# A change to a kernel

A Trainium2 kernel in raw Bass. Each change is traced through the code before it is run; then its result is given, and at the end why.

## The inputs

The reference program's inputs, by name, type and shape:

~~~text
x: float32 [384, 1024]
src: int32 [6528]
dst: int32 [6528]
edge_type_5: int32 [6528]
L0_gnn_edge_type_weights: float32 [4]
L0_gnn_wq: float32 [1024, 1024]
L0_gnn_bq: float32 [1024]
L0_gnn_wk: float32 [1024, 1024]
L0_gnn_bk: float32 [1024]
L0_gnn_wv: float32 [1024, 1024]
L0_gnn_bv: float32 [1024]
L0_gnn_wiq: float32 [1024, 1024]
L0_gnn_biq: float32 [1024]
L0_gnn_wik: float32 [1024, 1024]
L0_gnn_bik: float32 [1024]
L0_gnn_wiv: float32 [1024, 1024]
L0_gnn_biv: float32 [1024]
L0_gnn_wo: float32 [1024, 1024]
L0_gnn_bo: float32 [1024]
L0_ffn_clip_x: float32 [1]
L0_ffn_clip_down: float32 [1]
L0_ffn_w_gate: float32 [352, 1024]
L0_ffn_w_up: float32 [352, 1024]
L0_ffn_w_down: float32 [1024, 352]
~~~

## The kernel

This version passes the check below. Parts that the changes do not touch are left out, as marked.

~~~python
from contextlib import ExitStack
import concourse.bass as bass
from concourse import mybir
F32 = mybir.dt.float32
F32R = mybir.dt.float32r
BF16 = mybir.dt.bfloat16
F16 = mybir.dt.float16
I32 = mybir.dt.int32
ALU = mybir.AluOpType
ACT = mybir.ActivationFunctionType
X_AXIS = mybir.AxisListType.X
AXES = (X_AXIS, mybir.AxisListType.XY)
P = 128
N = 384
NT = N // P
C = 1024
KT = C // P
D = 64
HC = C // 2
E = 6528
EPS = 7
EC = 8 * EPS
ONE_HOT = (7, 6)
I_F = 352
I_TILES = [(0, P), (P, P), (2 * P, I_F - 2 * P)]
IT = len(I_TILES)
RING = 4
STAGE = 2
PIECES = [slice(q * C // 4, (q + 1) * C // 4) for q in range(4)]
CV, CIV, CQ, CK, CPAIR, CO = 0, 8, 16, 24, 32, 48
# ... lines 31 to 36 stand in the diff
SCALE = 1.0 / D ** 0.5
# ... lines 38 to 44 stand in the diff
        def sem(name):
            return ctx.enter_context(nc.semaphore(name))
        X = sb("X", [P, NT, C], F32)
        XT = [sb(f"XT{i}", [P, KT, N], F32R) for i in range(2)]
        AT = [sb(f"AT{i}", [P, KT, N], F32R) for i in range(2)]
        QT = [sb(f"QT{i}", [P, KT, N], F32R) for i in range(2)]
        V2 = sb("V2", [P, NT, C], F32)
        stage = sb("stage", [P, STAGE, C], F32)
        ring = [sb(f"ring{i}", [P, RING, C], F32R) for i in range(2)]
        scratch = sb("scratch", [P, 3 * NT * N], F32)
# ... lines 55 to 59 left out
        guT = sb("guT", [P, KT, 2 * I_F], BF16)
        wdT = sb("wdT", [P, IT, C], BF16)
        ident = sb("ident", [P, P], F32)
        wide = sb("wide", [P, 5 * P], BF16)
        tri = sb("tri", [P, P], BF16)
        iota = sb("iota", [P, N], F16)
# ... lines 66 to 73 stand in the diff
        diag = sb("diag", [P, P], BF16)
        ew = sb("ew", [P, 8, 4], F32)
        clip = sb("clip", [P, 4, 2], F32)
        stats = sb("stats", [P, NT, 2, 6], F32)
# ... lines 78 to 87 stand in the diff
        PROJ, TPOSE, OUT = 0, 2, 1
        def score_bank(p, h, m):
# ... lines 90 to 108 stand in the diff
        at += IT * N // 2
        xq = [area.bitcast(BF16).rearrange("p (t c) -> p t c", t=NT)
              for area in (stage[:, 1, 0:NT * HC // 2], scratch[:, at:at + NT * HC // 2])]
# ... lines 112 to 119 stand in the diff
                return [ring[i][:, c, :] for i in range(2)]
            area, at_c = (QT, (c - RING) * C) if c < 7 else (AT, 0)
# ... lines 122 to 124 left out
        stage_in = [sem(f"stage_in{i}") for i in range(STAGE)]
        w_high = sem("w_high")
        w_low = sem("w_low")
        w_used = sem("w_used")
        x_in = [sem(f"x_in{i}") for i in range(NT)]
        edges_in = sem("edges_in")
        small_in = sem("small_in")
        bc_in = sem("bc_in")
        bo_added = sem("bo_added")
        consts = sem("consts")
# ... lines 135 to 138 left out
        y_ready = sem("y_ready")
        t_full = sem("t_full")
        t_high = sem("t_high")
        t_low = sem("t_low")
# ... lines 143 to 157 stand in the diff
        s_full = [sem(f"s_full{h}") for h in range(2)]
        s_seen = sem("s_seen")
# ... lines 160 to 170 left out
        ds_turned = sem("ds_turned")
# ... lines 172 to 184 left out
        scales_ready = sem("scales_ready")
        gu_full = sem("gu_full")
        sig_ready = sem("sig_ready")
# ... lines 188 to 195 left out
        class Chain:
            def __init__(self, eng, s):
                self.eng, self.sem, self.n = eng, s, 0
            def link(self, ins):
                ins.then_inc(self.sem, 1)
                self.n = self.n + 1
            def join(self):
                self.eng.wait_ge(self.sem, self.n)
            def step(self, ins):
                self.link(ins)
                self.join()
        block = ctx.enter_context(nc.Block())
        @block.sync
        def _(sp):
# ... lines 210 to 226 stand in the diff
            def chunks(first, last):
                with sp.Fori(first // 2, last // 2) as i:
# ... lines 229 to 258 stand in the diff
            chunks(38, CHUNKS)
            sp.wait_ge(dsc_out, 16)
            sp.wait_ge(w_low, CHUNKS - 1)
            sp.dma_start(ds_bc, down_scale_row.rearrange("(a n) -> a n", a=1).to_broadcast([P, C])
                         ).then_inc(dsbc_in, 16)
            for m in range(NT):
                for hf in range(2):
                    cs = slice(hf * HC, (hf + 1) * HC)
# ... lines 267 to 270 left out
        def _(pool):
# ... lines 272 to 277 left out
            ins.then_inc(consts, 1)
            pool.wait_ge(consts, 5)
            pool.affine_select(out=ident[:, :], in_=ident[:, :], compare_op=ALU.not_equal, fill=1.0,
                               base=0, pattern=[[-1, P]], channel_multiplier=1).then_inc(consts, 1)
            pool.affine_select(out=wide[:, 2 * P:3 * P], in_=wide[:, 2 * P:3 * P], compare_op=ALU.not_equal,
                               fill=1.0, base=0, pattern=[[-1, P]], channel_multiplier=1).then_inc(consts, 1)
            pool.affine_select(out=tri[:, :], in_=tri[:, :], compare_op=ALU.is_ge,
                               fill=0.0, base=-1, pattern=[[1, P]], channel_multiplier=-1).then_inc(consts, 1)
# ... lines 286 to 291 stand in the diff
                    ins = pool.tensor_tensor(ring[1][:, slot, piece], stage[:, slot % STAGE, piece],
                                             ring[0][:, slot, piece].bitcast(F32), ALU.subtract)
# ... lines 294 to 309 stand in the diff
                pool.wait_ge(w_high, c + 1)
                high, low_part = wo_chunk(c - CO)
                pool.tensor_tensor(low_part, stage[:, c % STAGE, :], high.bitcast(F32), ALU.subtract).then_inc(w_low, 1)
            def pair_v(u):
                for h, r in enumerate(ROWS):
                    if u:
                        pool.wait_ge(o_full, 2 * u + h - 1)
                    pool.tensor_copy(VA[h][:, :, r], V2[:, :, u * P + h * D:u * P + h * D + D]).then_inc(vp_high, 1)
# ... lines 318 to 335 left out
            for t in range(0, 2 * NT, 2):
                pool.wait_ge(d_scaled, t + 1)
                pool.tensor_tensor(X[:, t // 2, 0:HC], X[:, t // 2, 0:HC], V2[:, t // 2, 0:HC], ALU.add
                                   ).then_inc(y_out[0], 1)
# ... lines 340 to 355 stand in the diff
                act.wait_ge(w_used, c + 1)
                act.activation(ring[0][:, slot, :], stage[:, slot % STAGE, :], ACT.Copy).then_inc(w_high, 1)
            def spare_high(c):
                act.wait_ge(stage_in[c % STAGE], 16 * (c // 2 + 1))
                act.wait_ge(w_used, RING + (CO if c == CHUNKS - 1 else CO - 1))
                act.activation(wo_chunk(c - CO)[0], stage[:, c % STAGE, :], ACT.Copy).then_inc(w_high, 1)
            def t_take(tau, bank, dst):
                act.wait_ge(t_full, tau + 1)
                act.activation(dst, PS[:, bank, 0:N], ACT.Copy).then_inc(t_high, 1)
            for m in range(NT):
                act.wait_ge(var_ready, m + 1)
# ... lines 367 to 372 stand in the diff
                with act.Fori(0, 2) as i:
                    for j in range(4):
                        high(2 * i + ((chunk0 + AHEAD + j) // 2), 4 * i + (chunk0 + AHEAD + j), (j + AHEAD) % RING)
                        act.wait_ge(w_used, 4 * i + (RING + chunk0 + j + 1))
                        act.activation(dst[0][:, bass.ds(4 * i + j, 1), :].rearrange("p k n -> p (k n)"),
# ... lines 378 to 401 stand in the diff
            act.activation(clip[:, 1, :], clip[:, 0, :], ACT.Exp, scale=-1.0).then_inc(soft_in, 1)
            early(QT, CQ, BIAS_Q)
            early(AT, CK, BIAS_K)
            def q_high(t):
                act.wait_ge(w_used, 2 * t + (RING + CPAIR + 1))
                act.activation(Q2[t % 2][0][:, :], PS[:, PROJ, 0:N], ACT.Identity,
                               bias=bias[:, BIAS_IQ + t:BIAS_IQ + t + 1]).then_inc(proj_high, 1)
# ... lines 409 to 484 left out
            for hf in range(2):
                for m in range(NT):
                    half = V2[:, m, hf * HC:(hf + 1) * HC]
                    act.activation(half, half, ACT.Copy, scale=rs[:, 5, m:m + 1]).then_inc(t_ready, 1)
            for k in range(KT // 2):
                act.wait_ge(xqt_full, k + 1)
                act.activation(xqT[:, 2 * k:2 * k + 2, :], xq_ps(k % 2), ACT.Copy).then_inc(xqt_evac, 1)
            act.wait_ge(scales_ready, 1)
# ... lines 493 to 499 stand in the diff
                               scale=gmx[0:iw, 12:13]).then_inc(ht_ready, 1)
            act.wait_ge(dsbc_in, 16)
            act.activation(ds_bc, ds_bc, ACT.Copy, scale=gmx[:, 10:11]).then_inc(ds_scaled, 1)
        @block.tensor
# ... lines 504 to 516 stand in the diff
                                    skip_group_check=True)
                return ins
            def begin(c, a):
                pe.wait_ge(w_low, c + 1)
                if a is not None:
                    pe.wait_ge(proj_low, a + 1)
            def part(slot, bank, src, ks, after=None, turned=False):
                w = [ring[i][:, slot, :].rearrange("p (k o) -> p k o", k=KT) for i in range(2)]
                for k in ks:
                    if turned:
                        pe.wait_ge(t_low, k + 3)
                    ins = passes(PS[:, PROJ + bank, 0:N], [w[i][:, k, :] for i in range(2)],
                                 [src[i][:, k, :] for i in range(2)], k == 0, k == KT - 1)
                    if after and k < KT - 1:
                        after(k)
                return ins
            def finish(ins):
                ins.then_inc(w_used, 1)
# ... lines 535 to 575 stand in the diff
                pe.wait_ge(oh_ready, e + 1)
                for s in range(NT):
                    ins = pe.matmul(PS[:, ACC + s, 0:N], onehot[:, slot, 0, s * P:(s + 1) * P],
                                    onehot[:, slot, 1, :], start=False, stop=False, skip_group_check=True)
                ins.then_inc(oh_used, 1)
            with pe.Fori(0, 2) as i:
# ... lines 582 to 589 stand in the diff
                                skip_group_check=True)
            ins.then_inc(code_full, 1)
# ... lines 592 to 599 stand in the diff
                        for h, r in enumerate(ROWS):
                            ins = pe.matmul(PS[:, score_bank(p, h, m), 0:N], Q2[p % 2][a][r, m * P:(m + 1) * P],
# ... lines 602 to 695 left out
            output(1, 0, (3,))
# ... lines 697 to 705 stand in the diff
                    pe.wait_ge(red_t, 3 * n + i + 1)
                    ins = pe.transpose(PS[0:1, row, i * P:(i + 1) * P], gmx[:, 4 * n + i:4 * n + i + 1], ident[:, :])
# ... lines 708 to 711 left out
                pe.matmul(PS[:, all_rows, 0:1], ones[:, :], gmx[0:1, 8:9], start=True, stop=True).then_inc(red_b, 1)
# ... lines 713 to 750 left out
        def _(dve):
# ... lines 752 to 761 stand in the diff
                chain.join()
                chain.step(dve.bn_aggr(mv[:, m, :], stats[:, m, :, :].rearrange("p a b -> p (a b)")))
                dve.tensor_scalar(rs[:, 0, m:m + 1], mv[:, m, 1:2], LN_EPS, None, ALU.add).then_inc(var_ready, 1)
            def norm(n, m):
                v, root, inv, two = (rs[:, c, m:m + 1] for c in range(4))
                dve.wait_ge(root_ready, NT * n + m + 1)
                chain.step(dve.reciprocal(inv, root))
                chain.step(dve.scalar_tensor_tensor(two, inv, v, root, ALU.mult, ALU.add))
                chain.step(dve.tensor_scalar(two, two, 0.5, None, ALU.mult))
# ... lines 771 to 864 stand in the diff
                    dve.wait_ge(oh_used, before + (min(s, ONE_HOT[1] - 1) + 1 + EPS))
                    dve.tensor_scalar(onehot[:, s, 0, :], iota[:, :], ecol[:, SRC, bass.ds(e, 1)],
                                      ecol[:, VAL, bass.ds(e, 1)], ALU.is_equal, ALU.mult)
                    dve.tensor_scalar(onehot[:, s, 1, :], iota[:, :], ecol[:, DST, bass.ds(e, 1)],
                                      None, ALU.is_equal).then_inc(oh_ready, 1)
# ... lines 870 to 982 left out
            for m in range(NT):
# ... lines 984 to 1011 left out
                chain.step(dve.reciprocal(inv, rs[:, 3, m:m + 1]))
                dve.tensor_tensor(gmx[:, m:m + 1], over[:, m:m + 1], inv, ALU.mult).then_inc(red_t, 1)
# ... lines 1014 to 1020 stand in the diff
            for hf in range(2):
                for m in range(NT):
                    dve.wait_ge(t_ready, NT * hf + m + 1)
                    round_off(V2[:, m, hf * HC:(hf + 1) * HC], xq[hf][:, m, :]).then_inc(xq_ready, 1)
# ... lines 1025 to 1037 stand in the diff
            greatest(1)
            dve.reciprocal(gmx[:, 12:13], gmx[:, 10:11]).then_inc(h_scale, 1)
            for i, (_, iw) in enumerate(I_TILES):
                dve.wait_ge(ht_ready, i + 1)
                round_off(hid[0:iw, i, :], hq[0:iw, i, :]).then_inc(hq_ready, 1)
            dve.wait_ge(hq_ready, IT)
# ... lines 1044 to 1053 left out
def layout(x, src, dst, edge_type_5, L0_gnn_edge_type_weights, L0_gnn_wq, L0_gnn_bq, L0_gnn_wk, L0_gnn_bk,
# ... lines 1055 to 1067 left out
    edge = [np.concatenate([np.asarray(a, np.int32), np.full(EC * P - E, f, np.int32)]).reshape(EC, P)
            for a, f in ((src, -1), (dst, -1), (edge_type_5, 1))]
    return {
# ... lines 1071 to 1077 stand in the diff
                                    ).reshape(2 * IT, P, C),
        "w_down": np.asarray(L0_ffn_w_down).reshape(KT, P, I_F),
    }
def kernel(**inputs):
    import numpy as np
    import concourse.bacc as bacc
    from concourse.bass_utils import run_bass_kernel_spmd
    nc = bacc.Bacc("TRN2", target_bir_lowering=False, num_devices=1)
# ... lines 1086 to 1094 stand in the diff
~~~

## The check

Each version is built for the chip and then run in the instruction-level simulator with its race detector on. The run must end, and the outputs must be finite and agree with the reference within bounds. A version can fail by a data race, a semaphore race, a deadlock, NaN or inf, wrong values, a read of memory that it has not written, or a refusal by the build. The simulator fills memory that was never written with NaN and refuses most reads of bytes that still belong to an earlier tile. The race detector takes semaphore waits and drains, with what follows from them, as order. Queue order serves between TensorE's matmuls and transposes, except in the row-tile case below; on another engine it does not order a compute instruction's write after an earlier compute instruction's read, whatever the distance. It also counts as data races, when nothing orders them, two engines on one PSUM bank and 32-partition quadrant, reads included; two matmuls from different row tiles of one tiling mode into one bank and quadrant; and two Pool instructions in which different Q7 cores both read or both write the same 16 partitions, the cores being counted from each operand's start partition. A wait on an engine's compute instruction covers its earlier compute instructions. Most reads of SBUF or PSUM bytes last written under another tensor's name are refused, padding included.

## Change 1, to the kernel above

~~~diff
--- before.py
+++ after.py
@@ -31,6 +31,8 @@
 CHUNKS = 56
 AHEAD = 2
 MAGIC = 1.5 * 2.0 ** 23
+HALF = 1536.0
+HALF_BITS = 0x6600
 NO_EDGE = -1e30
 QMAX = 127.0
 LN_EPS = 1e-5
@@ -38,7 +40,7 @@
 BIAS_V, BIAS_Q, BIAS_K, BIAS_IQ, BIAS_IK, BIAS_IV = (KT * i for i in range(6))
 CODE_LOW = -108
 def gnn_ffn(nc, x, weights, biases, bias_o, edge_cols, edge_rows, edge_w, clips,
-            w_gate_up, w_down, key_rows, down_scale_row, out):
+            w_gate_up, w_down, down_scale_row, out):
     with ExitStack() as ctx:
         def sb(name, shape, dt):
             return ctx.enter_context(nc.sbuf_tensor(name, shape, dt))
@@ -66,8 +68,13 @@
         ones = sb("ones", [1, P], F32)
         bias = sb("bias", [P, 6 * KT], F32)
         edges = sb("edges", [P, 3, EC], I32)
-        edge_row = sb("edge_row", [EC, 2, P], I32)
-        key_row = sb("key_row", [EC, P], F32)
+        erow = sb("erow", [2 * EC, P], I32)
+        rows = sb("rows", [2 * EC, P], F16)
+        sel = sb("sel", [2 * EC, EC], F16)
+        later = sb("later", [P, 8, P], BF16)
+        turner = sb("turner", [P, P], F16)
+        minus = sb("minus", [P, 1], F32)
+        fsc = sb("fsc", [P, 3, 2 * 4, 2], F32)
         ecol = sb("ecol", [P, 8, EC], F32)
         code_e = sb("code_e", [P, EC], I32)
         dup = sb("dup", [P, EC], F32)
@@ -78,10 +85,9 @@
         mv = sb("mv", [P, NT, 2], F32)
         rs = sb("rs", [P, 6, NT], F32)
         smx = sb("smx", [P, 4, 2 * NT], F32)
-        wsc = sb("wsc", [P, 3, 2 * IT], F32)
+        wsc = sb("wsc", [P, 2, 4], F32)
         kinds = sb("kinds", [P, 4], F32)
-        dsc = sb("dsc", [P, 4, KT], F32)
-        ds_row = key_row[0:KT, :]
+        ds_row = sb("ds_row", [KT, P], F32)
         gmx = sb("gmx", [P, 13], F32)
         nmean = sb("nmean", [P, NT], F32)
         PS = ctx.enter_context(nc.psum_tensor("PS", [P, 8, HC], F32))
@@ -90,19 +96,19 @@
             return 2 + h * NT + m if p < 7 else 2 + (2 * m + h) % 4
         def turn_bank(p, h, m):
             return 2 + h * NT + m if p < 7 else 2 + (h * NT + m) % 4
-        ACC = 4
-        INNER_V = (7, 6, 0)
-        key_bc = scratch[:, 0:2 * EPS * P].rearrange("p (b e j) -> p b e j", b=2, e=EPS)
-        same = scratch[:, 2 * EPS * P:2 * EPS * P + EPS * P // 2].bitcast(BF16).rearrange("p (e j) -> p e j", e=EPS)
+        ACC = 5
+        INNER_V = ((7, 6, 5), (0, 1, 4))
+        KEYS = 4
         onehot = scratch[:, 0:EPS * N].bitcast(BF16).rearrange("p (e s n) -> p e s n", e=EPS, s=2)
         gu_in = [V2[:, 0:2, HC:C], scratch[:, 0:C].rearrange("p (b c) -> p b c", b=2), V2[:, 0:2, 0:HC]]
         dn_in = [V2[:, 2, HC:HC + I_F], scratch[:, C:C + I_F], V2[:, 2, 0:I_F]]
-        at = 2 * EPS * P + EPS * P // 2
-        gu_q = scratch[:, at:at + C // 2].bitcast(BF16).rearrange("p (b c) -> p b c", b=2)
-        dn_q = scratch[:, at + C // 2:at + C // 2 + I_F // 2].bitcast(BF16)
+        gu_half = [a.bitcast(F16).rearrange("p b (c two) -> p b c two", two=2)[:, :, :, 0] for a in gu_in]
+        dn_half = [a.bitcast(F16).rearrange("p (c two) -> p c two", two=2)[:, :, 0] for a in dn_in]
+        FFN_BUF = (2, 0, 1, 2, 0, 1, 0, 1)
+        FFN_LANDED = (32, 32, 32, 48, 64, 64, 96, 80)
         SM = [scratch[:, h * NT * N:(h + 1) * NT * N].rearrange("p (t n) -> p t n", t=NT) for h in range(2)]
         mask = scratch[:, 2 * NT * N:3 * NT * N].rearrange("p (t n) -> p t n", t=NT)
-        bo_bc = guT[:, :, :].rearrange("p k i -> p (k i)")[:, 0:2 * C].bitcast(F32)
+        bo_bc = scratch[:, C + I_F:2 * C + I_F]
         at = KT * N // 2
         xqT = scratch[:, 0:at].bitcast(BF16).rearrange("p (k n) -> p k n", k=KT)
         hq = scratch[:, at:at + IT * N // 2].bitcast(BF16).rearrange("p (i n) -> p i n", i=IT)
@@ -112,8 +118,8 @@
         ds_bc = stage[:, 0, :]
         sig, hid = V2[:, :, 0:N], V2[:, :, HC:HC + N]
         iota_i = scratch[:, 3 * C:3 * C + N].bitcast(I32)
-        gu_ps = PS[:, 2, :].bitcast(BF16).rearrange("p (k i) -> p k i", k=KT)
-        dn_ps = PS[:, 3, :].bitcast(BF16)[:, 0:IT * P].rearrange("p (i o) -> p i o", i=IT)
+        gu_ps = PS[:, 2, :].bitcast(F16).rearrange("p (k i) -> p k i", k=KT)
+        dn_ps = PS[:, 3, :].bitcast(F16)[:, 0:IT * P].rearrange("p (i o) -> p i o", i=IT)
         WO, GATE, UP, DOWN, RED = ((0, 6), (7, 4), (5, 2)), (0, 1, 2), (3, 6, 7), (0, 1, 2, 3, 6, 7), ((1, 3), (4, 5))
         def wo_chunk(c):
             if c < RING:
@@ -143,15 +149,18 @@
         proj_high = sem("proj_high")
         proj_low = sem("proj_low")
         acc_free = sem("acc_free")
-        keys_made = sem("keys_made")
-        keys_out = sem("keys_out")
-        key_in = [sem(f"key_in{i}") for i in range(2)]
+        rows_ready = sem("rows_ready")
+        cols_ready = sem("cols_ready")
+        code_ready = sem("code_ready")
+        pool_chain = sem("pool_chain")
+        key_full = sem("key_full")
         key_used = sem("key_used")
         oh_ready = sem("oh_ready")
         oh_used = sem("oh_used")
         diag_ready = sem("diag_ready")
         code_full = sem("code_full")
-        ffn_in = [sem(f"ffn_in{i}") for i in range(2)]
+        ffn_in = [sem(f"ffn_in{i}") for i in range(3)]
+        iv_full = sem("iv_full")
         ffn_q = sem("ffn_q")
         ffn_full = sem("ffn_full")
         ffn_evac = sem("ffn_evac")
@@ -210,17 +219,17 @@
             def load(c, slot):
                 sp.dma_start(stage[:, slot, :], weights[bass.ds(c, 1), :, :].rearrange("c p n -> p (c n)")
                              ).then_inc(stage_in[slot], 16)
-            def load_ffn(i, j):
-                slot = j % 2
-                sp.wait_ge(ffn_q, 4 * i + (j + 1))
-                buf = 2 if i == 0 and slot == 1 else slot
+            def load_ffn(s, turned):
+                if turned:
+                    sp.wait_ge(ffn_full, turned)
+                i, j = s // 4, s % 4
+                buf = FFN_BUF[s]
                 if j < IT:
-                    sp.dma_start(gu_in[buf], w_gate_up[bass.ds(IT * i + j, 1), :, :].rearrange(
-                        "s p (b n) -> p (s b) n", b=2)
-                                 ).then_inc(ffn_in[slot], 16)
-                sp.dma_start(dn_in[buf], w_down[bass.ds(4 * i + j, 1), :, :].rearrange("s p n -> p (s n)")
-                             ).then_inc(ffn_in[slot], 16)
-            for t in (0, 2):
+                    sp.dma_start(gu_in[buf], w_gate_up[IT * i + j:IT * i + j + 1, :, :].rearrange(
+                        "s p (b n) -> p (s b) n", b=2)).then_inc(ffn_in[buf], 16)
+                sp.dma_start(dn_in[buf], w_down[s:s + 1, :, :].rearrange("s p n -> p (s n)")
+                             ).then_inc(ffn_in[buf], 16)
+            for t in range(NT):
                 sp.dma_start(X[:, t, :], x[t * P:(t + 1) * P, :]).then_inc(x_in[t], 16)
             for c in range(STAGE):
                 load(c, c)
@@ -229,30 +238,30 @@
                     for j in range(2):
                         sp.wait_ge(w_low, 2 * i + (j - 1))
                         load(2 * i + j, j)
-            chunks(2, 4)
-            sp.wait_ge(keys_made, 1)
-            sp.dma_start(key_rows, key_row[:, :]).then_inc(keys_out, 16)
-            sp.wait_ge(keys_out, 16)
-            def keys_and_chunks(first, last):
-                with sp.Fori(first, last) as i:
-                    for j in range(2):
-                        sp.wait_ge(key_used, 2 * i + (j + 1))
-                        sp.dma_start(key_bc[:, j, :, :], key_rows[bass.ds((2 * i + j) * EPS, EPS), :].unsqueeze(0)
-                                     .to_broadcast([P, EPS, P])).then_inc(key_in[j], 16)
-                        sp.wait_ge(w_low, 2 * i + (j + 3))
-                        load(2 * i + (j + 4), j)
-            keys_and_chunks(0, 2)
+            def next_chunk(c):
+                sp.wait_ge(w_low, c - 1)
+                load(c, c % STAGE)
+            next_chunk(2)
             sp.wait_ge(t_full, KT)
             load_ffn(0, 0)
-            keys_and_chunks(2, 3)
-            load_ffn(0, 1)
-            keys_and_chunks(3, 4)
-            for s in range(2, 8):
-                sp.wait_ge(w_low, s + 9)
-                load(s + 10, s % STAGE)
-                if s == 5:
-                    sp.wait_ge(key_used, 8 + 2)
-                load_ffn(s // 4, s % 4)
+            next_chunk(3)
+            load_ffn(1, 0)
+            next_chunk(4)
+            load_ffn(2, 0)
+            for c in range(5, 10):
+                next_chunk(c)
+            load_ffn(3, 1)
+            next_chunk(10)
+            load_ffn(4, 2)
+            next_chunk(11)
+            load_ffn(5, 3)
+            next_chunk(12)
+            next_chunk(13)
+            load_ffn(6, 5)
+            next_chunk(14)
+            load_ffn(7, 6)
+            for c in range(15, 18):
+                next_chunk(c)
             chunks(18, 38)
             sp.wait_ge(ds_made, 1)
             sp.dma_start(down_scale_row.rearrange("(s p) -> s p", p=P), ds_row[:, :]).then_inc(dsc_out, 16)
@@ -286,6 +295,33 @@
             pool.iota(iota_i, pattern=[[1, N]], base=0, channel_multiplier=0).then_inc(consts, 1)
             pool.iota(code_e[:, :], pattern=[[4, EC]], base=CODE_LOW + 127,
                       channel_multiplier=0).then_inc(consts, 1)
+            pool.memset(minus[:, :], -HALF)
+            pool.memset(gmx[:, 4:4 + IT], 0.0)
+            pool.memset(fsc[:, :, :, :], 1.0)
+            pool.memset(turner[:, :], 0.0).then_inc(consts, 1)
+            pool.memset(sel[:, :], 0.0).then_inc(consts, 1)
+            pool.wait_ge(consts, 12)
+            pool.affine_select(out=turner[:, :], in_=turner[:, :], compare_op=ALU.not_equal, fill=1.0,
+                               base=0, pattern=[[-1, P]], channel_multiplier=1).then_inc(consts, 1)
+            chain = Chain(pool, pool_chain)
+            chain.step(pool.affine_select(out=sel[:, :], in_=sel[:, :], compare_op=ALU.not_equal, fill=float(N),
+                                          base=0, pattern=[[-1, EC]], channel_multiplier=1))
+            pool.affine_select(out=sel[:, :], in_=sel[:, :], compare_op=ALU.not_equal, fill=1.0,
+                               base=-EC, pattern=[[-1, EC]], channel_multiplier=1).then_inc(rows_ready, 1)
+            SRC, DST, KEY, TYP, NEG, VAL = range(6)
+            pool.wait_ge(edges_in, 2 * 16)
+            pool.tensor_copy(rows[:, :], erow[:, :]).then_inc(rows_ready, 1)
+            chain.link(pool.tensor_copy(ecol[:, SRC, :], edges[:, 0, :]))
+            chain.link(pool.tensor_copy(ecol[:, DST, :], edges[:, 1, :]))
+            chain.step(pool.tensor_scalar(ecol[:, TYP, :], edges[:, 2, :], 4.0, -1.0, ALU.min, ALU.add))
+            chain.link(pool.tensor_scalar(ecol[:, KEY, :], ecol[:, SRC, :], float(N), None, ALU.mult))
+            chain.step(pool.tensor_scalar(ecol[:, NEG, :], ecol[:, TYP, :], 0.0, 4.0, ALU.is_lt, ALU.mult))
+            chain.link(pool.tensor_tensor(ecol[:, KEY, :], ecol[:, KEY, :], ecol[:, DST, :], ALU.add))
+            chain.step(pool.tensor_tensor(ecol[:, TYP, :], ecol[:, TYP, :], ecol[:, NEG, :], ALU.add))
+            chain.step(pool.tensor_scalar(ecol[:, TYP, :], ecol[:, TYP, :], 0.25, 1.0, ALU.mult, ALU.add))
+            pool.wait_ge(code_ready, 1)
+            pool.tensor_tensor(ecol[:, VAL, :], ecol[:, TYP, :], code_e[:, :].bitcast(F32), ALU.mult
+                               ).then_inc(cols_ready, 1)
             def low(c, slot):
                 pool.wait_ge(w_high, c + 1)
                 for piece in PIECES:
@@ -294,16 +330,17 @@
                 ins.then_inc(w_low, 1)
             for c in range(CIV):
                 low(c, c % RING)
-                if c == 2:
-                    pool.wait_ge(bc_in, 16)
-                    pool.wait_ge(y_ready, NT)
-                if c >= 2:
-                    m, hf = (c - 2) // 2, c % 2
+            pool.wait_ge(bc_in, 16)
+            pool.wait_ge(y_ready, NT)
+            for c in range(CIV, CIV + 8):
+                low(c, c % RING)
+                if c < CIV + 2 * NT:
+                    m, hf = (c - CIV) // 2, c % 2
                     cs = slice(hf * HC, (hf + 1) * HC)
                     pool.tensor_tensor(X[:, m, cs], X[:, m, cs], bo_bc[:, cs], ALU.add).then_inc(bo_added, 1)
-            with pool.Fori(0, 6) as i:
+            with pool.Fori(0, 4) as i:
                 for j in range(4):
-                    low(4 * i + (CIV + j), j)
+                    low(4 * i + (CQ + j), j)
             for c in range(CPAIR, CPAIR + 4):
                 low(c, c % RING)
             def spare_low(c):
@@ -340,16 +377,14 @@
         @block.scalar
         def _(act):
             chain = Chain(act, act_chain)
-            act.dma_start(X[:, 1, :], x[P:2 * P, :]).then_inc(x_in[1], 16)
-            act.dma_start(edge_row[:, :, :], edge_rows).then_inc(edges_in, 16)
             act.dma_start(edges[:, :, :], edge_cols).then_inc(edges_in, 16)
+            act.dma_start(erow[:, :], edge_rows).then_inc(edges_in, 16)
             act.dma_start(bias[:, :], biases).then_inc(small_in, 16)
             act.dma_start(ew[:, 0, :], edge_w.rearrange("(a n) -> a n", a=1).to_broadcast([P, 4])
                           ).then_inc(small_in, 16)
             act.dma_start(clip[:, 0, :], clips.rearrange("(a n) -> a n", a=1).to_broadcast([P, 2])
                           ).then_inc(small_in, 16)
-            act.dma_start(bo_bc, bias_o.rearrange("(a n) -> a n", a=1).to_broadcast([P, C])).then_inc(bc_in, 16)
-            act.wait_ge(consts, 10)
+            act.wait_ge(consts, 13)
             chain.step(act.activation(rs[:, 4, :], kinds[:, 0:NT], ACT.Sqrt))
             def high(c2, c, slot):
                 act.wait_ge(stage_in[slot % STAGE], 16 * (c2 + 1))
@@ -367,6 +402,9 @@
                 act.activation(rs[:, 1, m:m + 1], rs[:, 0, m:m + 1], ACT.Sqrt).then_inc(root_ready, 1)
                 if m < AHEAD:
                     high(0, m, m)
+                if m == 1:
+                    act.dma_start(bo_bc, bias_o.rearrange("(a n) -> a n", a=1).to_broadcast([P, C])
+                                  ).then_inc(bc_in, 16)
             for k in range(KT):
                 t_take(k, k, XT[0][:, k, :])
             def early(dst, chunk0, bias0):
@@ -378,24 +416,37 @@
                                        PS[:, PROJ + j % 2, 0:N], ACT.Identity,
                                        bias=bias[:, bass.ds(4 * i + (bias0 + j), 1)]).then_inc(proj_high, 1)
             act.wait_ge(small_in, 3 * 16)
-            early(AT, CV, BIAS_V)
-            act.wait_ge(bo_added, 2 * NT)
-            with act.Fori(0, 2) as i:
-                for j in range(4):
-                    high(2 * i + ((CIV + AHEAD + j) // 2), 4 * i + (CIV + AHEAD + j), (j + AHEAD) % RING)
-                    if j == 3:
-                        act.wait_ge(w_used, 4 * i + (RING + CIV + 4))
-                        act.wait_ge(ffn_q, 4 * i + (4 + 2))
-                        for m in range(NT):
-                            act.activation(V2[:, m, bass.ds(i * HC, HC)], PS[:, INNER_V[m], :], ACT.Copy
-                                           ).then_inc(acc_free, 1)
-                    act.wait_ge(ffn_full, 4 * i + (j + 1))
-                    if j < IT:
-                        i0, iw = I_TILES[j]
-                        act.activation(guT[:, :, bass.ds(I_F * i + i0, iw)], gu_ps[:, :, 0:iw], ACT.Copy)
-                    for t, (_, iw) in enumerate(I_TILES):
-                        ins = act.activation(wdT[0:iw, t, bass.ds(4 * P * i + j * P, P)], dn_ps[0:iw, t, :], ACT.Copy)
-                    ins.then_inc(ffn_evac, 1)
+            def ffn_take(s):
+                i, j = s // 4, s % 4
+                act.wait_ge(ffn_full, s + 1)
+                if j < IT:
+                    i0, iw = I_TILES[j]
+                    act.activation(guT[:, :, I_F * i + i0:I_F * i + i0 + iw], gu_ps[:, :, 0:iw], ACT.Identity,
+                                   bias=minus[:, 0:1])
+                cs, last = slice(s * P, (s + 1) * P), I_TILES[2][1]
+                act.activation(wdT[:, 0:2, cs], dn_ps[:, 0:2, :], ACT.Identity, bias=minus[:, 0:1])
+                act.activation(wdT[0:last, 2, cs], dn_ps[0:last, 2, :], ACT.Identity, bias=minus[0:last, 0:1]
+                               ).then_inc(ffn_evac, 1)
+            for s in range(8):
+                high((s + AHEAD) // 2, s + AHEAD, (s + AHEAD) % RING)
+                if s == 7:
+                    ffn_take(0)
+                act.wait_ge(w_used, RING + s + 1)
+                act.activation(AT[0][:, s, :], PS[:, PROJ + s % 2, 0:N], ACT.Identity,
+                               bias=bias[:, BIAS_V + s:BIAS_V + s + 1]).then_inc(proj_high, 1)
+            for s in range(8):
+                high((s + CIV + AHEAD) // 2, s + CIV + AHEAD, (s + AHEAD) % RING)
+                if s < 7:
+                    ffn_take(s + 1)
+                if s % 4 == 3:
+                    act.wait_ge(ffn_full, (4, 8)[s // 4])
+                    for m in range(NT):
+                        if m < NT - 1:
+                            act.wait_ge(iv_full, 2 * (s // 4) + m + 1)
+                        else:
+                            act.wait_ge(w_used, RING + CIV + s + 1)
+                        act.activation(V2[:, m, s // 4 * HC:(s // 4 + 1) * HC], PS[:, INNER_V[s // 4][m], :], ACT.Copy
+                                       ).then_inc(acc_free, 1)
             chain.step(act.activation(ew[:, 1, :], ew[:, 0, :], ACT.Abs))
             chain.step(act.activation(ew[:, 2, :], ew[:, 1, :], ACT.Exp, scale=-1.0))
             act.activation(ew[:, 3, :], ew[:, 2, :], ACT.Ln, bias=1.0).then_inc(soft_in, 1)
@@ -493,7 +544,7 @@
             for i, (_, iw) in enumerate(I_TILES):
                 act.wait_ge(gu_full, i + 1)
                 act.activation(sig[0:iw, i, :], PS[0:iw, GATE[i], 0:N], ACT.Sigmoid,
-                               scale=wsc[0:iw, 2, i:i + 1]).then_inc(sig_ready, 1)
+                               scale=wsc[0:iw, 0, i:i + 1]).then_inc(sig_ready, 1)
             act.wait_ge(h_scale, 1)
             for i, (_, iw) in enumerate(I_TILES):
                 act.activation(hid[0:iw, i, :], hid[0:iw, i, :], ACT.Copy,
@@ -504,13 +555,21 @@
         def _(pe):
             pe.sem_inc(w_used, RING)
             pe.sem_inc(oh_used, EPS)
-            pe.wait_ge(consts, 10)
+            pe.wait_ge(consts, 13)
+            def keep_clock(n, columns=slice(0, N)):
+                for _ in range(n):
+                    pe.matmul(PS[:, 0, columns], wide[:, 0:P], wide[:, 0:columns.stop - columns.start],
+                              start=True, stop=True)
+            spare_columns = slice(N, HC)
+            keep_clock(48, spare_columns)
             for m in range(NT):
                 pe.wait_ge(y_ready, m + 1)
                 for k in range(KT):
                     ins = pe.transpose(PS[:, k, m * P:(m + 1) * P], V2[:, m, k * P:(k + 1) * P], ident[:, :])
                     if m == NT - 1:
                         ins.then_inc(t_full, 1)
+                if m < NT - 1:
+                    keep_clock(14, spare_columns)
             def passes(outs, lhs, rhs, start, stop):
                 for n, (a, b) in enumerate(((0, 0), (0, 1), (1, 0))):
                     ins = pe.matmul(outs, lhs[a], rhs[b], start=start and n == 0, stop=stop and n == 2,
@@ -535,41 +594,61 @@
             def project(c, a, slot, src):
                 begin(c, a)
                 finish(part(slot, slot % 2, src, range(KT)))
-            with pe.Fori(0, 2) as i:
-                for j in range(4):
-                    begin(4 * i + j, 4 * i + j)
-                    pe.wait_ge(t_low, j + 3)
-                    finish(part(j, j % 2, XT, range(KT), turned=j == 0))
-            def ffn_turn(i, j):
-                pe.wait_ge(ffn_q, 4 * i + (j + 3))
-                pe.wait_ge(ffn_evac, 4 * i + (j + 1))
-                if j < IT:
-                    iw = I_TILES[j][1]
+            def ffn_turn(s):
+                pe.wait_ge(ffn_q, s + 1)
+                if s:
+                    pe.wait_ge(ffn_evac, s)
+                buf = FFN_BUF[s]
+                if s % 4 < IT:
+                    iw = I_TILES[s % 4][1]
                     for k in range(KT):
-                        pe.transpose(gu_ps[:, k, 0:iw], gu_q[0:iw, k // 4, k % 4 * P:(k % 4 + 1) * P], wide[0:iw, 2 * P:2 * P + iw])
+                        pe.transpose(gu_ps[:, k, 0:iw], gu_half[buf][0:iw, k // 4, k % 4 * P:(k % 4 + 1) * P],
+                                     turner[0:iw, 0:iw])
                 for t, (i0, iw) in enumerate(I_TILES):
-                    ins = pe.transpose(dn_ps[0:iw, t, :], dn_q[:, i0:i0 + iw], wide[:, 2 * P:3 * P])
+                    ins = pe.transpose(dn_ps[0:iw, t, :], dn_half[buf][:, i0:i0 + iw], turner[:, :])
                 ins.then_inc(ffn_full, 1)
-            with pe.Fori(0, 2) as i:
-                for j in range(4):
-                    pe.wait_ge(w_low, 4 * i + (CIV + j + 1))
+            def keys(g):
+                if g > 1:
+                    pe.wait_ge(key_used, g - 1)
+                for n in range(4):
+                    e = 4 * g + n
+                    ins = pe.matmul(PS[:, KEYS + g % 2, n * P:(n + 1) * P],
+                                    sel[:, e:e + 1].to_broadcast([2 * EC, P]), rows[:, :], start=True, stop=True,
+                                    skip_group_check=True)
+                ins.then_inc(key_full, 1)
+            for s in range(8):
+                begin(s, s)
+                finish(part(s % RING, s % 2, XT, range(KT), turned=s == 0))
+                if s == 0:
+                    pe.wait_ge(rows_ready, 2)
+                for g in (2 * s, 2 * s + 1):
+                    if g < 13:
+                        keys(g)
+                if s > 5:
+                    ffn_turn(s - 6)
+            for c in range(8):
+                i, j = c // 4, c % 4
+                pe.wait_ge(w_low, CIV + c + 1)
+                if i == 0:
                     pe.wait_ge(proj_low, 2 * j + 4)
-                    w = [ring[s][:, j, :].rearrange("p (k o) -> p k o", k=2) for s in range(2)]
+                w = [ring[s][:, c % RING, :].rearrange("p (k o) -> p k o", k=2) for s in range(2)]
+                for m in range(NT):
+                    if c == 0 and m == 2:
+                        pe.wait_ge(key_used, 13)
+                    if c == 4 and m == 0:
+                        pe.wait_ge(proj_low, 8 + 2)
                     for k2 in range(2):
                         k = 2 * j + k2
-                        for m in range(NT):
-                            if k == 0:
-                                pe.wait_ge(acc_free, NT * i + (m + 1))
-                                if m == 2:
-                                    pe.wait_ge(proj_low, 7 + 2)
-                            ins = passes(PS[:, INNER_V[m], :], [AT[s][:, k, m * P:(m + 1) * P] for s in range(2)],
-                                         [w[s][:, k2, :] for s in range(2)], k == 0, k == KT - 1)
-                    ins.then_inc(w_used, 1)
-                    ffn_turn(i, j)
+                        ins = passes(PS[:, INNER_V[i][m], :], [AT[s][:, k, m * P:(m + 1) * P] for s in range(2)],
+                                     [w[s][:, k2, :] for s in range(2)], k == 0, k == KT - 1)
+                    if j == 3 and m < NT - 1:
+                        ins.then_inc(iv_full, 1)
+                finish(ins)
+                if c < 6:
+                    ffn_turn(c + 2)
             pe.wait_ge(diag_ready, 1)
+            pe.wait_ge(acc_free, NT)
             for s in range(NT):
-                if ACC + s == INNER_V[1]:
-                    pe.wait_ge(acc_free, 3 * NT - 1)
                 pe.matmul(PS[:, ACC + s, 0:N], diag[:, :], wide[:, (2 - s) * P:(5 - s) * P], start=True, stop=False,
                           skip_group_check=True)
             def edge(e, slot):
@@ -582,8 +661,8 @@
                 for j in range(4):
                     first = 2 * sum(ONE_HOT) * i + (sum(ONE_HOT) * (j // 2) + ONE_HOT[0] * (j % 2))
                     begin(4 * i + (CQ + j), 4 * i + (8 + j))
-                    if j == 0:
-                        pe.wait_ge(acc_free, 3 * NT)
+                    if j < 2:
+                        pe.wait_ge(acc_free, (NT + 1, 2 * NT)[j])
                     finish(part(j, j % 2, XT, range(KT), lambda k: edge(first + k, k) if k < ONE_HOT[j % 2] else None))
             for s in range(NT):
                 ins = pe.matmul(PS[:, ACC + s, 0:N], wide[:, 0:P], wide[:, 0:N], start=False, stop=True,
@@ -592,8 +671,8 @@
             with pe.Fori(0, 2) as i:
                 for j in range(4):
                     project(4 * i + (CK + j), 4 * i + (16 + j), j, XT)
-            pe.wait_ge(ffn_evac, 8 + 1)
-            pe.transpose(PS[0:KT, TPOSE, 0:P], dsc[:, 1, :], ident[:, :]).then_inc(ds_turned, 1)
+            pe.wait_ge(ffn_evac, 8)
+            pe.transpose(PS[0:KT, TPOSE, 0:P], fsc[:, 1, :, 1], ident[:, :]).then_inc(ds_turned, 1)
             def score(p, tiles):
                 for m in tiles:
                     for n, (a, b) in enumerate(((0, 0), (0, 1), (1, 0))):
@@ -697,9 +776,6 @@
             output(1, 1, (3,))
             output(2, 0, range(4))
             output(2, 1, range(4))
-            def keep_clock(n):
-                for _ in range(n):
-                    pe.matmul(PS[:, 0, 0:N], wide[:, 0:P], wide[:, 0:N], start=True, stop=True)
             def reduce_max(n):
                 row, all_rows = RED[n]
                 for i in range(3):
@@ -752,10 +828,6 @@
             chain = Chain(dve, dve_chain)
             dve.sem_inc(t_low, 2)
             dve.sem_inc(proj_low, 2)
-            dve.sem_inc(acc_free, NT)
-            dve.sem_inc(key_used, 2)
-            dve.sem_inc(ffn_q, 2)
-            dve.sem_inc(ffn_evac, 1)
             def moments(m):
                 for g in range(2):
                     chain.link(dve.bn_stats(stats[:, m, g, :], X[:, m, g * HC:(g + 1) * HC]))
@@ -771,94 +843,71 @@
                 chain.step(dve.reciprocal(inv, two))
                 dve.tensor_scalar(V2[:, m, :], X[:, m, :], mv[:, m, 0:1], inv,
                                   ALU.subtract, ALU.mult).then_inc(y_ready, 1)
+            dve.wait_ge(consts, 10)
+            dve.tensor_scalar(code_e[:, :], code_e[:, :], 23, None, ALU.logical_shift_left).then_inc(code_ready, 1)
+            dve.tensor_copy(iota[:, :], iota_i)
+            dve.tensor_scalar(diag[:, :], ident[:, :], 1.75 * 2.0 ** (CODE_LOW - 4), None,
+                              ALU.mult).then_inc(diag_ready, 1)
             for m in range(NT):
                 dve.wait_ge(x_in[m], 16)
                 moments(m)
                 if m:
                     norm(0, m - 1)
             norm(0, NT - 1)
-            dve.wait_ge(edges_in, 2 * 16)
-            dve.scalar_tensor_tensor(key_row[:, :], edge_row[:, 0, :], float(N), edge_row[:, 1, :],
-                                     ALU.mult, ALU.add).then_inc(keys_made, 1)
             def t_rest(tau, bank, high, low):
                 dve.wait_ge(t_high, tau + 1)
                 dve.tensor_tensor(low, PS[:, bank, 0:N], high.bitcast(F32), ALU.subtract).then_inc(t_low, 1)
             for k in range(KT):
                 t_rest(k, k, XT[0][:, k, :], XT[1][:, k, :])
             SRC, DST, KEY, TYP, NEG, VAL = range(6)
-            chain.link(dve.tensor_copy(ecol[:, SRC, :], edges[:, 0, :]))
-            chain.link(dve.tensor_copy(ecol[:, DST, :], edges[:, 1, :]))
-            chain.step(dve.tensor_scalar(ecol[:, TYP, :], edges[:, 2, :], 4.0, -1.0, ALU.min, ALU.add))
-            chain.link(dve.scalar_tensor_tensor(ecol[:, KEY, :], ecol[:, SRC, :], float(N), ecol[:, DST, :],
-                                                ALU.mult, ALU.add))
-            chain.step(dve.tensor_scalar(ecol[:, NEG, :], ecol[:, TYP, :], 0.0, 4.0, ALU.is_lt, ALU.mult))
-            chain.step(dve.tensor_tensor(ecol[:, TYP, :], ecol[:, TYP, :], ecol[:, NEG, :], ALU.add))
-            chain.step(dve.tensor_scalar(ecol[:, TYP, :], ecol[:, TYP, :], 0.25, 1.0, ALU.mult, ALU.add))
-            dve.wait_ge(consts, 10)
-            chain.step(dve.tensor_scalar(code_e[:, :], code_e[:, :], 23, None, ALU.logical_shift_left))
-            chain.link(dve.tensor_tensor(ecol[:, VAL, :], ecol[:, TYP, :], code_e[:, :].bitcast(F32), ALU.mult))
-            chain.link(dve.tensor_copy(iota[:, :], iota_i))
-            chain.link(dve.memset(gmx[:, 4:4 + IT], 0.0))
-            dve.tensor_scalar(diag[:, :], ident[:, :], 1.75 * 2.0 ** (CODE_LOW - 4), None,
-                              ALU.mult).then_inc(diag_ready, 1)
             def tile_low(a, k, b, dst, col):
                 dve.wait_ge(proj_high, a + 1)
                 at_k = [dst[s][:, bass.ds(k, 1), :].rearrange("p k n -> p (k n)") for s in range(2)]
                 dve.scalar_tensor_tensor(at_k[1], PS[:, PROJ + b, 0:N], bias[:, bass.ds(col, 1)],
                                          at_k[0].bitcast(F32), ALU.add, ALU.subtract).then_inc(proj_low, 1)
             dve.wait_ge(small_in, 3 * 16)
-            def to_ints(both, turned):
-                for src, _, sc, col in both:
-                    chain.link(dve.tensor_reduce(sc[:, 0, col], src, AXES[len(src.shape) - 2], ALU.max, apply_absolute_value=True))
-                chain.join()
-                for _, _, sc, col in both:
-                    chain.link(dve.tensor_scalar(sc[:, 1, col], sc[:, 0, col], 1.0 / QMAX, None, ALU.mult))
-                chain.join()
-                for _, _, sc, col in both:
-                    chain.link(dve.reciprocal(sc[:, 2, col], sc[:, 1, col]))
-                chain.join()
-                for src, _, sc, col in both:
-                    chain.link(dve.tensor_scalar(src, src, sc[:, 2, col], MAGIC, ALU.mult, ALU.add))
-                chain.join()
-                dve.wait_ge(ffn_evac, turned)
-                for src, q, _, _ in both:
-                    ins = dve.tensor_scalar(q, src, MAGIC, None, ALU.subtract)
-                ins.then_inc(ffn_q, 1)
-            def later_edge(s, b, n):
-                dve.wait_ge(key_in[b], n)
-                cols = bass.ds(s * EPS, EPS) if not isinstance(s, int) else slice(s * EPS, (s + 1) * EPS)
-                dve.wait_ge(key_used, s + 2)
-                chain.step(dve.tensor_tensor(same[:, :, :], key_bc[:, b, :, :],
-                                             ecol[:, KEY, cols].unsqueeze(2).to_broadcast([P, EPS, P]),
-                                             ALU.is_equal))
-                chain.step(dve.tensor_tensor(same[:, :, :], same[:, :, :],
-                                             tri[:, :].unsqueeze(1).to_broadcast([P, EPS, P]), ALU.mult))
-                dve.tensor_reduce(dup[:, cols], same[:, :, :], X_AXIS, ALU.max).then_inc(key_used, 1)
-            def ffn_step(i, j):
-                dve.wait_ge(ffn_in[j % 2], [64 * i + 32, 48 * i + 32, 64 * i + 64, 48 * i + 48][j])
-                buf = 2 if i == 0 and j % 2 == 1 else j % 2
-                gu = [(gu_in[buf], gu_q, wsc, bass.ds(IT * i + j, 1))] if j < IT else []
-                to_ints(gu + [(dn_in[buf], dn_q, dsc, bass.ds(4 * i + j, 1))], 4 * i + (j + 1))
-            base = chain.n
-            with dve.Fori(0, 3) as i:
-                for b in range(2):
-                    chain.n = 4 * i + (base + 2 * b)
-                    tile_low(2 * i + b, 2 * i + b, b, AT, 2 * i + (BIAS_V + b))
-                    later_edge(2 * i + b, b, 16 * i + 16)
-            chain.n = base + 12
-            tile_low(6, 6, 0, AT, BIAS_V + 6)
-            ffn_step(0, 0)
-            tile_low(7, 7, 1, AT, BIAS_V + 7)
-            ffn_step(0, 1)
-            later_edge(6, 0, 4 * 16)
-            ffn_step(0, 2)
-            later_edge(7, 1, 4 * 16)
-            dve.wait_ge(key_used, 8 + 2)
-            chain.step(dve.tensor_scalar(dup[:, :], dup[:, :], -1.0, 1.0, ALU.mult, ALU.add))
-            chain.step(dve.tensor_tensor(ecol[:, VAL, :], ecol[:, VAL, :], dup[:, :], ALU.mult))
+            def once(g):
+                if g > 1:
+                    dve.wait_ge(key_used, g - 1)
+                dve.wait_ge(key_full, g + 1)
+                for n in range(4):
+                    e = 4 * g + n
+                    ins = dve.scalar_tensor_tensor(later[:, g % 2 * 4 + n, :], PS[:, KEYS + g % 2, n * P:(n + 1) * P],
+                                                   ecol[:, KEY, e:e + 1], tri[:, :], ALU.is_equal, ALU.mult,
+                                                   accum_out=dup[:, e:e + 1])
+                ins.then_inc(key_used, 1)
+            def ffn_step(s):
+                buf, j = FFN_BUF[s], s % 4
+                dve.wait_ge(ffn_in[buf], FFN_LANDED[s])
+                if j < IT:
+                    chain.link(dve.tensor_reduce(fsc[:, 0, s, 0:1], gu_in[buf], AXES[1], ALU.max,
+                                                 apply_absolute_value=True))
+                chain.step(dve.tensor_reduce(fsc[:, 0, s, 1:2], dn_in[buf], AXES[0], ALU.max,
+                                             apply_absolute_value=True))
+                both = slice(0 if j < IT else 1, 2)
+                chain.step(dve.tensor_scalar(fsc[:, 1, s, both], fsc[:, 0, s, both], 1.0 / QMAX, None, ALU.mult))
+                chain.step(dve.reciprocal(fsc[:, 2, s, both], fsc[:, 1, s, both]))
+                if j < IT:
+                    dve.tensor_scalar(gu_in[buf], gu_in[buf], fsc[:, 2, s, 0:1], MAGIC + HALF_BITS, ALU.mult, ALU.add)
+                dve.tensor_scalar(dn_in[buf], dn_in[buf], fsc[:, 2, s, 1:2], MAGIC + HALF_BITS, ALU.mult, ALU.add
+                                  ).then_inc(ffn_q, 1)
+            dve.wait_ge(consts, 13)
+            dve.wait_ge(cols_ready, 1)
+            for s in range(8):
+                tile_low(s, s, s % 2, AT, BIAS_V + s)
+                for g in (2 * s, 2 * s + 1):
+                    if g < 13:
+                        once(g)
+                if s > 4:
+                    ffn_step(s - 5)
+            dve.wait_ge(key_used, 13)
+            used = slice(0, 4 * 13)
+            chain.step(dve.scalar_tensor_tensor(ecol[:, VAL, used], dup[:, used], 0.0, ecol[:, VAL, used],
+                                                ALU.is_equal, ALU.mult))
             for s in range(3, 8):
-                ffn_step(s // 4, s % 4)
+                ffn_step(s)
             dve.wait_ge(ffn_full, 8)
+            dve.wait_ge(bo_added, 2 * NT)
             def one_hot(first, before, n):
                 for s in range(n):
                     e = first + s
@@ -1014,7 +1063,8 @@
             greatest(0)
             chain.step(dve.reciprocal(gmx[:, 11:12], gmx[:, 9:10]))
             dve.tensor_scalar(rs[:, 5, :], rs[:, 2, :], gmx[:, 11:12], None, ALU.mult).then_inc(x_scaled, 1)
-            dve.tensor_scalar(wsc[:, 2, :], wsc[:, 1, :], gmx[:, 9:10], 2.0, ALU.mult, ALU.mult).then_inc(scales_ready, 1)
+            dve.tensor_scalar(wsc[:, :, :], fsc[:, 1, :, 0].rearrange("p (g i) -> p g i", g=2), gmx[:, 9:10], 2.0,
+                              ALU.mult, ALU.mult).then_inc(scales_ready, 1)
             def round_off(src, dst):
                 chain.step(dve.tensor_scalar(src, src, QMAX, -QMAX - 1.0, ALU.min, ALU.max))
                 return dve.tensor_scalar(dst, src, MAGIC, MAGIC, ALU.add, ALU.subtract)
@@ -1025,13 +1075,13 @@
             for i, (_, iw) in enumerate(I_TILES):
                 sg, ht = sig[0:iw, i, :], hid[0:iw, i, :]
                 dve.wait_ge(sig_ready, i + 1)
-                chain.link(dve.scalar_tensor_tensor(ht, PS[0:iw, GATE[i], 0:N], wsc[0:iw, 2, i:i + 1], sg,
+                chain.link(dve.scalar_tensor_tensor(ht, PS[0:iw, GATE[i], 0:N], wsc[0:iw, 0, i:i + 1], sg,
                                                     ALU.mult, ALU.mult))
             chain.join()
             for i, (_, iw) in enumerate(I_TILES):
                 ht = hid[0:iw, i, :]
                 dve.wait_ge(gu_full, IT + i + 1)
-                chain.step(dve.scalar_tensor_tensor(ht, PS[0:iw, UP[i], 0:N], wsc[0:iw, 2, IT + i:IT + i + 1], ht,
+                chain.step(dve.scalar_tensor_tensor(ht, PS[0:iw, UP[i], 0:N], wsc[0:iw, 1, i:i + 1], ht,
                                                     ALU.mult, ALU.mult))
                 dve.tensor_reduce(gmx[0:iw, 4 + i:5 + i], ht, X_AXIS, ALU.max, apply_absolute_value=True
                                   ).then_inc(red_t, 1)
@@ -1071,7 +1121,7 @@
         "x": np.asarray(x), "weights": weights, "biases": np.ascontiguousarray(biases),
         "bias_o": np.asarray(L0_gnn_bo),
         "edge_cols": np.ascontiguousarray(np.stack(edge).transpose(2, 0, 1)),
-        "edge_rows": np.ascontiguousarray(np.stack(edge[:2]).transpose(1, 0, 2)),
+        "edge_rows": np.concatenate(edge[:2]),
         "edge_w": np.asarray(L0_gnn_edge_type_weights),
         "clips": np.concatenate([np.asarray(L0_ffn_clip_x), np.asarray(L0_ffn_clip_down)]),
         "w_gate_up": np.concatenate([np.asarray(L0_ffn_w_gate), ones, np.asarray(L0_ffn_w_up), ones]
@@ -1086,9 +1136,8 @@
     arrays = {f"in_{k}": np.ascontiguousarray(v) for k, v in layout(**inputs).items()}
     args = [nc.dram_tensor(f"in_{n}", arrays[f"in_{n}"].shape, mybir.dt.from_np(arrays[f"in_{n}"].dtype),
                            kind="ExternalInput").ap() for n in NAMES]
-    key_rows = nc.dram_tensor("key_rows", (EC, P), F32, kind="Internal").ap()
     down_scale_row = nc.dram_tensor("down_scale_row", (C,), F32, kind="Internal").ap()
     out = nc.dram_tensor("out", (N, C), F32, kind="ExternalOutput").ap()
-    gnn_ffn(nc, *args, key_rows, down_scale_row, out)
+    gnn_ffn(nc, *args, down_scale_row, out)
     result = run_bass_kernel_spmd(nc, [arrays], core_ids=[0])
     return result.results[0]["out"]
~~~

### Trace

1. Hunks in order.
- Constants `HALF`, `HALF_BITS`; `key_rows` is dropped.
- New SBUF tensors: `erow`, `rows`, `sel`, `later`, `turner`, `minus`, `fsc`, `ds_row`; `wsc` is reshaped.
- `ACC` 4→5, `INNER_V` banks (7,6,5),(0,1,4), `KEYS` banks 4,5; f16 views of three FFN buffers; `bo_bc` moves to `scratch[1376:2400]`; `gu_ps`, `dn_ps` become F16.
- New semaphores, among them a third `ffn_in`.
- SP: all `X` loads, new FFN load order.
- Pool: memsets, `sel`, `rows`, `ecol`; the bias add moves to chunks 8–13.
- ACT: `consts` 13, `ffn_take`, unrolled loops.
- PE: `keep_clock`, `keys`, `ffn_turn`, inner V, `acc_free` counts, `fsc` transpose.
- DVE: pre-increments removed, `once`, `ffn_step`, `wsc`.
- Host: `edge_rows` becomes [112,128].

2. Pool constants. `consts` stands at 10 after the iotas; the `turner` memset makes 11, `sel` 12, the `turner` select 13. `minus`, `gmx` and `fsc` are set earlier on Pool, so the waits for 13 on ACT, PE and DVE cover them. The two `sel` selects are joined by `chain.step`. All new Pool operands start at partition 0, so no two Q7 cores share partitions. In the `ecol` chain KEY reads SRC after the TYP step, and `KEY + DST` follows the NEG step. VAL waits `code_ready`, which DVE raises after `consts` 10, and Pool needs nothing from DVE before that point.

3. Key values. `sel[k,e]` is 384 at k=e and 1 at k=56+e, so the matmul gives 384·src+dst of row e on every partition. 384 and −1..383 are exact in f16, and the sum, below 147456, is exact in fp32. Four `start=True` matmuls share a bank in disjoint columns. The Trainium skill (PSUM — Partial Sum Buffer) states that the first flag clears bits, not data; nothing accumulates here. Is stopping at g=12 a loss? E = 6528 = 51·128, so columns 51–55 are padding with src −1, which matches no `iota` value. Their VAL is finite, since 19+4·55 = 239 is below 255. `dup[:, 52:56]` is never read (`used`). The Trainium skill does not say how `accum_out` folds or whether a step-0 stationary operand is accepted.

4. Banks 4 and 5. Do the keys hit banks that `t_rest` still reads? `part(..., turned=True)` at s=0 waits `t_low` ≥ k+3 up to 10, so all eight banks are drained before `keys(0)`; this also replaces the removed `t_low, j+3` wait. `keys(2)` waits `key_used` 1 (`once(0)`, bank 4), and `keys(12)` waits 11 (`once(10)`, bank 4). `once(g)` waits `key_full` g+1, and its own `key_used` g−1 wait orders the rewrite of `later`. Each `once` instruction has one PSUM input.

5. `keep_clock` writes bank 0, columns 384:512, before and between the transposes. `t_full` rises only at m=2, after the last such call, so no reader of bank 0 overlaps it.

6. FFN buffers, order (2,0,1,2,0,1,0,1). Running totals: buffer 2 reaches 32, 48; buffer 0 reaches 32, 64, 96; buffer 1 reaches 32, 64, 80, with s=3 and s=7 loading one DMA each. These equal `FFN_LANDED`. Reloads: s=3 waits `ffn_full` 1 (turn 0), s=4 waits 2, s=5 waits 3, s=6 waits 5 (turn 4, buffer 0), s=7 waits 6 (turn 5, buffer 1). Each is the previous reader, so no later DMA can fill an earlier count. The first loads into `V2` follow `t_full` ≥ 8. ACT writes `V2[:, m, 0:HC]` after `ffn_full` 4 (last use of buffer 2) and the upper half after 8.

7. Rounding. MAGIC is 0x4B400000, so the low half-word holds 0x6600+q. As f16, 0x6600 is 1536 with spacing 1 from 1024 to 2048, and |q| ≤ 127 stays inside. Index 0 of the pair is the low half. The transpose outputs have unit step and even runs (128, 96), the form that the same PSUM page gives as landing correctly. ACT subtracts 1536 through `minus` and reads only `dn_ps[0:96, 2]` of the third tile. `fsc[:, 1, s, 0]` for s=3 and 7 holds the memset 1.0, and g=s//4 maps gate and up to `wsc[:,0]` and `wsc[:,1]`.

8. Can SP, ACT, PE and DVE form a cycle?
- `load_ffn(3,1)` follows chunk 9. Turn 0 (PE s=6) needs `ffn_q` 1 from DVE s=5, which needs only chunks ≤5.
- Turn 1 needs `ffn_take(0)`, behind `high` of chunk 9 (`w_used` 10, six chunks done), which is reachable.
- Turn 2 (c=0) needs take 1, behind chunk 10, loaded before `load_ffn(4,2)`.
- Turn 4 (c=2) needs take 3, behind chunk 12, loaded before `load_ffn(6,5)`.
- Turn 5 needs take 4, behind chunk 13, loaded before `load_ffn(7,6)`.
- Turn 7 needs take 6, behind chunk 15, loaded after `ffn_full` 6.
- `ffn_evac` ends at 8, the value that the `fsc` transpose waits for. Pool runs `low` for 0–7, 8–15, 16–31, then 32 onward.
No wait depends on work queued behind it.

9. Inner V. For j, the tiles k=2j, 2j+1 need `proj_low` 2j+4, which is the wait. Bank 5 is first written after `key_used` 13, which also frees bank 4 for i=1. Banks 0 and 1 follow `proj_low` 10. ACT reads m=0,1 after `iv_full` 1,2 and later 3,4, and m=2 after `w_used` 16 and 20, while PE writes other banks. Banks 2 and 3 alternate through `ffn_full` and `ffn_evac`.

10. `acc_free` now starts at 0. The `ACC` banks 5,6,7 wait for 3, the copies out of 7,6,5. The Q projection into bank 0 waits for 4 and into bank 1 for 6. The readers of `ACC` and the waits before the score banks lie in omitted lines.

11. `scratch`. `bo_bc` begins where `dn_in[1]` ends (1376) and ends before `iota_i` (3072). `onehot` spans 0:2688 and covers both `bo_bc` and buffer 1; DVE waits `ffn_full` 8 and `bo_added` 6 before writing it. Pool's adds into `X` wait `bc_in` and `y_ready` 3. The copy into `iota` has no increment, but later chain joins on DVE cover it. SBUF grows by about 2 KiB per partition; lines 55–59 are omitted, so no total can be formed.

12. Weighing. Every printed count matches and no unordered access appears. The riskiest new access is the `onehot` write over `bo_bc`, closed by `dve.wait_ge(bo_added, 2 * NT)`; next is the reuse of bank 5, closed by `pe.wait_ge(key_used, 13)`. The remaining risk is a build refusal of the broadcast or strided PE operands or of the operations moved to Pool, and the omitted users of `ACC`. The version is expected to pass.

Verdict before the run: it passes the check (chance of passing: 66 in 100).

### Result

The version passed the check. It also gave the right result on a Trainium2 chip.

## Why change 1 passed

A near version read memory that it had not written, or went out of bounds:

~~~text
RuntimeError: Attempt to read data for sbuf tensor dup (id: 48) accessed memory that's partially uninitialized
~~~

From that version to this one:

~~~diff
--- before.py
+++ after.py
@@ -902,5 +902,6 @@
                     ffn_step(s - 5)
             dve.wait_ge(key_used, 13)
-            chain.step(dve.scalar_tensor_tensor(ecol[:, VAL, :], dup[:, :], 0.0, ecol[:, VAL, :],
+            used = slice(0, 4 * 13)
+            chain.step(dve.scalar_tensor_tensor(ecol[:, VAL, used], dup[:, used], 0.0, ecol[:, VAL, used],
                                                 ALU.is_equal, ALU.mult))
             for s in range(3, 8):
~~~

The tightest place is the hand-over from `once` to the duplicate mask. `dup` has `EC` = 56 columns. The old `later_edge` ran for s = 0..7 with `EPS` = 7 columns each and filled all 56, so the old kernel could read `dup[:, :]` whole. The new `once(g)` runs only `if g < 13` and writes `accum_out=dup[:, e:e + 1]` for e = 4g+n = 0..51. No printed line writes columns 52–55.

The near version kept `dup[:, :]`, read those four columns, and was stopped with "sbuf tensor dup ... partially uninitialized". The rule comes from the check and that message: most reads of unwritten bytes are refused, this one of `dup` among them. `used = slice(0, 4 * 13)` cuts the read to the 52 written columns, and `dve.wait_ge(key_used, 13)` orders it after the last `once`.

No edge is lost. E = 6528 = 51·128, so columns 51–55 are padding with src −1, which matches no `iota` value. Their `VAL`, written by Pool over all 56 columns with exponent codes up to 19+4·55 = 239, is finite, so a one-hot made from them would be zero. On a chip the wider read would likely have been harmless, since `is_equal` gives 0 or 1 on padding columns (not run).

The trace in hindsight. Step 3 decided it: it tied the stop at g=12 to the padding and noted that `used` keeps `dup[:, 52:56]` unread. Step 12 left this access out of its ranking.

Step 8 is false in "needs only chunks ≤5": `tile_low(5)` waits `proj_high` 6, which ACT raises after `high` of chunk s+AHEAD = 7. The bound is chunks ≤7, still loaded before `load_ffn(3, 1)`, so no cycle follows.

Steps 10 and 11 rested on left-out lines (readers of `ACC`, the SBUF total). The build and the chip result settle the open doubts: the broadcast `sel` operand, the strided F16 transposes, the Pool operations and `accum_out` all work here.

To carry over. When a change shortens the loop that fills a buffer column by column, count the columns it now writes and check every later full-width read such as `dup[:, :]` against that count; then check that the skipped columns are padding only.
